# A change to a kernel

A Trainium2 kernel in raw Bass. Each change is traced through the code before it is run; then its result is given, and at the end why.

## The inputs

From the reference program:

~~~python
kernel_name = 'mk_conv_preact_d2_conv_nchw192_665ca9'
~~~

The reference program's inputs, by name, type and shape:

~~~text
x: float32 [16, 192, 32, 32]
L0_conv_ln_w: float32 [192]
L0_conv_ln_b: float32 [192]
L0_conv_w_up: float32 [192, 768]
L0_conv_b_up: float32 [768]
L0_conv_conv_k: float32 [384, 4]
L0_conv_conv_b: float32 [384]
L0_conv_w_q: float32 [384, 384]
L0_conv_w_k: float32 [384, 384]
L0_conv_w_i: float32 [1152, 12]
L0_conv_b_i: float32 [12]
L0_conv_w_f: float32 [1152, 12]
L0_conv_b_f: float32 [12]
L0_conv_skip: float32 [384]
L0_conv_mh_w: float32 [384]
L0_conv_mh_b: float32 [384]
L0_conv_w_down: float32 [384, 192]
L0_conv_b_down: float32 [192]
L0_conv_w_lin: float32 [192, 192]
L0_conv_b_lin: float32 [192]
L0_conv_conv2_w: float32 [192, 192, 3, 3]
L0_conv_conv2_b: float32 [192]
L0_conv_bn_g: float32 [192]
L0_conv_bn_b: float32 [192]
L1_conv_norm1_w: float32 [192]
L1_conv_norm1_b: float32 [192]
L1_conv_in_proj_w: float32 [902, 192]
L1_conv_conv_w: float32 [512, 4]
L1_conv_conv_b: float32 [512]
L1_conv_dt_bias: float32 [6]
L1_conv_A_log: float32 [6]
L1_conv_D_skip: float32 [6]
L1_conv_ssm_norm_w: float32 [384]
L1_conv_out_proj_w: float32 [192, 384]
L1_conv_norm2_w: float32 [192]
L1_conv_norm2_b: float32 [192]
L1_conv_ffn_w1: float32 [384, 192]
L1_conv_ffn_b1: float32 [384]
L1_conv_ffn_w2: float32 [192, 384]
L1_conv_ffn_b2: float32 [192]
~~~

## The kernel

This version passes the check below. Parts that the changes do not touch are left out, as marked.

~~~python
from contextlib import ExitStack
import concourse.bass as bass
from concourse import mybir
F32 = mybir.dt.float32
BF16 = mybir.dt.bfloat16
ALU = mybir.AluOpType
ACT = mybir.ActivationFunctionType
AX = mybir.AxisListType.X
B, C, HW = 16, 192, 32
T = HW * HW
CH = C // 2
INNER = 2 * C
G3 = INNER // 128
NT = T // 512
L = 128
NCH = T // L
# ... lines 17 to 34 left out
    at, out = 0, {}
# ... lines 36 to 44 left out
    def __init__(self, sem, per_image, unit=1):
        self.sem, self.per_image, self.unit = sem, per_image, unit
    def at(self, image, count):
        return (image * self.per_image + count) * self.unit
def later(image):
    return not (isinstance(image, int) and image == 0)
class Own:
    def __init__(self, sem):
        self.sem, self.count, self.per_image, self.image, self.before = sem, 0, 0, 0, 0
# ... lines 54 to 61 left out
    def step(self):
        self.count += 1
        return 1
    def value(self):
        return self.before + self.image * self.per_image + self.count
def over_images(eng, own, body, after=None, first=2):
# ... lines 68 to 79 left out
def layer0(nc, ctx, d, shared):
    def sb(name, shape, dt=F32):
        return ctx.enter_context(nc.sbuf_tensor(name, shape, dt))
    def signal(name, per_image, unit=1):
        return Signal(ctx.enter_context(nc.semaphore(name)), per_image, unit)
    bank = shared["bank"]
# ... lines 86 to 90 left out
    Wup = sb("Wup", [CH, 2, 2 * INNER])
    Wq = sb("Wq", [128, G3, INNER])
    Wk = sb("Wk", [128, G3, INNER])
# ... lines 94 to 101 left out
    arena = sb("arena", [128, NCH * NH0 * V0 + 2 * (NCH // 2) * INNER])
    w_num, w_dd = NCH * NH0 * V0, NCH // 2 * INNER
# ... lines 104 to 112 left out
    WT = arena[:, ATS["b_sel0"][1]:ATS["b_sel0"][1] + 2 * G3 * INNER].rearrange("p (c n) -> p c n", c=2 * G3)
# ... lines 114 to 122 left out
    KT = sb("KT", [128, 2, INNER])
# ... lines 124 to 207 left out
    own_v = Own(ctx.enter_context(nc.semaphore("vector_own")))
# ... lines 209 to 216 left out
    in_half = lambda k: slice(NORM[k][0] % 4 * INNER, (NORM[k][1] - NORM[k][0] // 4 * 4) * INNER)
# ... lines 218 to 249 left out
    def _(pool):
# ... lines 251 to 260 left out
        def body(i):
# ... lines 262 to 264 left out
            nc.gpsimd.tensor_tensor(X2[:, :, :], X2[:, :, :], XG[:, :, :], ALU.add).then_inc(rx_ready.sem, 1)
# ... lines 266 to 270 left out
            for c in range(NCH):
                for g in range(G3):
# ... lines 273 to 281 left out
                    if 2 <= j < 2 + G3:
                        nc.gpsimd.tensor_scalar(XA[:, j - 2, :], XA[:, j - 2, :], w128("skip", j - 2), w128("mh_b", j - 2),
                                                ALU.mult, ALU.add).then_inc(u_ready.sem, 1)
# ... lines 285 to 519 left out
    def _(act):
        A = nc.scalar.activation
# ... lines 522 to 532 left out
        def body(i, rest=True):
# ... lines 534 to 546 left out
            act.wait_ge(own_a.sem, own_a.value())
            for n in range(NT):
                A(RS[:, span(n)], RS[:, span(n)], ACT.Exp, scale=-0.5).then_inc(rs_ready.sem, 1)
            if has_conv:
                conv_out(i - 1, 1)
            for n in range(NT):
                act.wait_ge(hn_ready.sem, hn_ready.at(i, n + 1))
                for c in range(2):
                    A(H[:, c, span(n)], H[:, c, span(n)], ACT.Identity,
                      bias=w96("ln_b", c), scale=w96("ln_w", c)).then_inc(h_ready.sem, 1)
# ... lines 557 to 578 left out
            for c in range(NCH):
                act.wait_ge(vt_mm.sem, vt_mm.at(i, c + 1))
                A(heads(VE[:, c, :], V0)[:, :, 0:DH0], heads(bank[4 + c % 2][:, 0:INNER], DH0), ACT.Copy).then_inc(vt_evac.sem, 1)
# ... lines 582 to 589 left out
            act.wait_ge(own_a.sem, own_a.value())
            A(R[:, 2, :], R[:, 0, :], ACT.Abs).then_inc(own_a.sem, own_a.step())
            act.wait_ge(own_a.sem, own_a.value())
            A(R[:, 2, :], R[:, 2, :], ACT.Exp, scale=-1.0).then_inc(own_a.sem, own_a.step())
            act.wait_ge(own_a.sem, own_a.value())
            A(R[:, 2, :], R[:, 2, :], ACT.Ln, bias=1.0).then_inc(row_i.sem, 1)
            def queries(w):
                act.wait_ge(qk_mm.sem, qk_mm.at(i, w + 1))
                A(Q[:, w // 2, span(w % 2)], bank[w % 4][:, :], ACT.Copy).then_inc(q_evac.sem, 1)
            for w in range(4):
                queries(w)
            for part in range(3):
# ... lines 602 to 606 left out
                A(AB3[p, :, :], AB[p, :, :], ACT.Copy).then_inc(part_cast.sem, 1)
# ... lines 608 to 612 left out
            def keys(c):
# ... lines 614 to 616 left out
                A(KT[:, c % 2, :], bank[7][:, 0:INNER], ACT.Copy).then_inc(kt_evac.sem, 1)
# ... lines 618 to 644 left out
    def _(dve):
        V = nc.vector
# ... lines 647 to 658 left out
        def body(i, rest=True):
# ... lines 660 to 668 left out
            dve.wait_ge(own_v.sem, own_v.value())
# ... lines 670 to 674 left out
            dve.wait_ge(own_v.sem, own_v.value())
            V.tensor_tensor(gs[:, :, 2], gs[:, :, 0], gs[:, :, 6], ALU.subtract).then_inc(own_v.sem, own_v.step())
            dve.wait_ge(own_v.sem, own_v.value())
            V.tensor_tensor(gs[:, :, 2], gs[:, :, 2], gs[:, :, 2], ALU.mult).then_inc(gn_dev.sem, 1)
            dve.wait_ge(gn_var.sem, gn_var.at(i, 1))
            V.scalar_tensor_tensor(gs[:, :, 3], bank[6][0:CH, 8:10], GN_EPS, gs[:, :, 7],
                                   ALU.add, ALU.add).then_inc(gn_sum.sem, 1)
# ... lines 682 to 704 left out
            dve.wait_ge(own_v.sem, own_v.value())
            if later(i):
                dve.wait_ge(hT_evac.sem, hT_evac.at(i - 1, 6))
            for g in range(G3):
# ... lines 709 to 712 left out
                V.tensor_scalar(XA[:, g, :], XIN[:, g, 0:T], w128("conv_k", 4 * g), w128("conv_b", g),
                                ALU.mult, ALU.add).then_inc(own_v.sem, own_v.step())
                for t in range(1, TAPS):
                    dve.wait_ge(own_v.sem, own_v.value())
                    ins = V.scalar_tensor_tensor(
                        XA[:, g, :], XIN[:, g, t:t + T], w128("conv_k", 4 * g + t), XA[:, g, :], ALU.mult, ALU.add)
# ... lines 719 to 725 left out
            dve.wait_ge(own_v.sem, own_v.value())
            V.tensor_tensor_scan(R[:, 2, :], reset, R[:, 3, :], 0.0, ALU.mult, ALU.add).then_inc(own_v.sem, own_v.step())
            V.memset(MX[:, 0:1], 0.0).then_inc(own_v.sem, own_v.step())
            V.tensor_tensor_scan(MX[:, 1:1 + T], R[:, 3, :], R[:, 1, :], 0.0, ALU.add, ALU.max).then_inc(own_v.sem, own_v.step())
            dve.wait_ge(own_v.sem, own_v.value())
# ... lines 731 to 735 left out
            V.tensor_tensor(by_chunk(R[:, 0, :]), by_chunk(AB[0:12, 1, :]), spread(MX[:, 0:T:L]), ALU.add).then_inc(own_v.sem, own_v.step())
            V.tensor_tensor(by_chunk(R[:, 3, :]), by_chunk(AB[0:12, 0, :]),
                            spread(AB[0:12, 1, L - 1::L]), ALU.add).then_inc(row_gx.sem, 1)
# ... lines 739 to 756 left out
            def state(c):
# ... lines 758 to 768 left out
                for g in range(G3):
                    o = slice(g * HG * V0, (g + 1) * HG * V0)
                    ins = V.scalar_tensor_tensor(ST[:, o], ST[:, o], DEC[:, g, c:c + 1], TC[:, o], ALU.mult, ALU.add)
# ... lines 772 to 779 left out
            def total(c):
# ... lines 781 to 784 left out
                else:
                    dve.wait_ge(inter_used.sem, inter_used.at(i, c))
                    V.tensor_tensor(out, bank[6][:, 0:NH0 * V0], TI[:, :], ALU.add).then_inc(num_done.sem, 1)
# ... lines 788 to 793 left out
            def center(k):
# ... lines 795 to 798 left out
                dve.wait_ge(own_v.sem, own_v.value())
# ... lines 800 to 802 left out
                V.scalar_tensor_tensor(dd, sm[:, 1, at].unsqueeze(2).broadcast_to([128, n, DH0]),
                                       -1.0 / DH0, num[:, :, 0:DH0], ALU.mult, ALU.add).then_inc(dd_ready.sem, 1)
            def spread_of(k):
# ... lines 806 to 808 left out
                dve.wait_ge(own_v.sem, own_v.value())
                V.scalar_tensor_tensor(sm[:, 2, at], sm[:, 1, at], 1.0 / DH0, sm[:, 0, at],
                                       ALU.mult, ALU.add).then_inc(arg_ready.sem, 1)
            def normalise(k):
                dve.wait_ge(rho_ready.sem, rho_ready.at(i, k + 1))
                at, n, num, dd, _ = views(k)
                V.tensor_tensor(dd, dd, sm[:, 3, at].unsqueeze(2).broadcast_to([128, n, DH0]),
                                ALU.mult).then_inc(hn_tok.sem, 1)
            def gate(half):
                dve.wait_ge(u_ready.sem, u_ready.at(i, 3))
                for g in range(G3):
# ... lines 820 to 822 left out
                    V.scalar_tensor_tensor(TZ[:, :], bank[hT_bank[half * G3 + g]][:, :], w128("mh_w", g),
                                           XA[:, g, span(half)], ALU.mult, ALU.add).then_inc(hT_evac.sem, 1)
# ... lines 825 to 827 left out
            for c in range(NCH):
# ... lines 829 to 845 left out
                if 2 <= c <= 5:
                    normalise(c - 2)
# ... lines 848 to 851 left out
            normalise(4)
            spread_of(5)
            normalise(5)
# ... lines 855 to 860 left out
            for w in range(4):
                m, n = w // 2, w % 2
                dve.wait_ge(down_mm.sem, down_mm.at(i, w + 1))
                V.scalar_tensor_tensor(
                    YP[:, m, 1 + 16 * n:17 + 16 * n, 1:1 + HW], bank[w][0:CH, :].rearrange("p (r s) -> p r s", s=HW),
                    w96("b_down", m), X2[:, m, span(n)].rearrange("p (r s) -> p r s", s=HW), ALU.add, ALU.add).then_inc(y_done.sem, 1)
        over_images(dve, own_v, body, lambda i: body(i, rest=False))
def layer1(nc, ctx, d, shared, out):
    def sb(name, shape, dt=F32):
        return ctx.enter_context(nc.sbuf_tensor(name, shape, dt))
    def signal(name, per_image, unit=1):
        return Signal(ctx.enter_context(nc.semaphore(name)), per_image, unit)
    bank = shared["bank"]
# ... lines 874 to 876 left out
    KX = INNER + NS
    Win = sb("Win", [CH, 2, 2 * INNER + 2 * NS + NH1])
    Wout = sb("Wout", [128, G3, C])
    Wf1 = sb("Wf1", [CH, 2, INNER])
# ... lines 881 to 901 left out
    ZT = sb("ZT", [128, NCH, INNER])
    XT = sb("XT", [128, NCH, KX])
    XD = sb("XD", [128, 2, INNER])
    XW = sb("XW", [128, 2, INNER])
# ... lines 906 to 914 left out
    ST = sb("m_ST", [NS, INNER])
    TI = sb("m_TI", [128, INNER])
    YT = sb("YT", [128, NCH, INNER])
    JK = sb("JK", [128, INNER])
    SS = sb("SS", [128, NCH])
    RR = sb("RR", [128, NCH])
# ... lines 921 to 927 left out
    yt = YT[:, :, :].rearrange("p c n -> p (c n)")
# ... lines 929 to 935 left out
    setup = signal("m_setup", 0)
    n_setup = 11
    y_loaded = signal("y_loaded", 1, 16)
    x_loaded = signal("m_x_loaded", 1, 16)
    y_scaled = signal("y_scaled", 2)
    y_leaky = signal("y_leaky", 1)
    x1_ready = signal("x1_ready", 1)
    gn_stats = signal("m_gn_stats", 1)
    gn_mean = signal("m_gn_mean", 1)
    gn_dev = signal("m_gn_dev", 1)
    gn_var = signal("m_gn_var", 1)
    gn_sum = signal("m_gn_sum", 1)
    gn_rstd = signal("m_gn_rstd", 1)
    xg_ready = signal("m_xg_ready", 2)
    ln2 = {n: signal(f"ln2_{n}", c) for n, c in
           [("mean", 2), ("d", 2), ("sq", 2), ("var", 2), ("ln", 2), ("rs", 2), ("hn", 2), ("h", 4)]}
    ht_mm = signal("ht_mm", 4)
    ht_evac = signal("ht_evac", 4)
    hv_ready = signal("hv_ready", 1)
    hr_ready = signal("hr_ready", 1)
    ht_ready = signal("ht_ready", NCH)
    u_stored = signal("u_stored", 2, 16)
    u_loaded = signal("u_loaded", 1, 16)
    in_mm = signal("in_mm", 18)
    in_evac = signal("in_evac", 18)
    conv_done = signal("m_conv_done", XBC_T)
    xs_ready = signal("xs_ready", 5)
    row_sp = signal("row_sp", 1)
    cu_ready = signal("cu_ready", 1)
    part_cast = signal("m_part_cast", 3)
    part_left = signal("m_part_left", 2)
    row_w = signal("row_w", 1)
    row_we = signal("row_we", 1)
    g_ready = signal("g_ready", 2)
    w_ready = signal("w_ready", 1)
    dg_ready = signal("dg_ready", 1)
    gw_mm = signal("m_gw_mm", 2)
    gt_ready = signal("m_gt_ready", 2)
    xt_mm = signal("xt_mm", NCH)
    xt_evac = signal("xt_evac", NCH)
    xd_ready = signal("xd_ready", NCH)
    xw_ready = signal("xw_ready", NCH)
    xu_ready = signal("xu_ready", NCH)
    s_mm = signal("s_mm", NCH)
    e_mm = signal("e_mm", 2 * NCH)
    x_exp = signal("m_x_exp", 2 * NCH)
    p_ready = signal("m_p_ready", 2 * NCH)
    state_mm = signal("m_state_mm", NCH - 1)
    st_ready = signal("m_st_ready", NCH - 1)
    o_mm = signal("m_o_mm", NCH)
# ... lines 986 to 992 stand in the diff
    rr_ready = signal("rr_ready", NCH)
    yn_ready = signal("yn_ready", NCH)
    gT_mm = signal("gT_mm", NCH)
    gT_evac = signal("gT_evac", NCH)
    out_mm = signal("out_mm", 4)
    xf_ready = signal("xf_ready", 4)
    xf_copied = signal("xf_copied", 2)
    xs_added = signal("xs_added", 1)
    xx_ready = signal("xx_ready", 4)
    xx_moved = signal("xx_moved", 1)
    f1_mm = signal("f1_mm", 6)
    f1_evac = signal("f1_evac", 6)
    f2_mm = signal("f2_mm", 4)
    out_ready = signal("out_ready", 4)
    stored = signal("stored", 1, 16)
    own_v = Own(ctx.enter_context(nc.semaphore("m_vector_own")))
    own_f = Own(ctx.enter_context(nc.semaphore("m_vector_front_own")))
    own_a = Own(ctx.enter_context(nc.semaphore("m_scalar_own")))
    block_ctx = ctx.enter_context(nc.Block())
    x_in = d["x"].rearrange("b (c p) h w -> b p c (h w)", p=CH)
    x_out = out.rearrange("b (c p) h w -> b p c (h w)", p=CH)
    u_by_token = d["u"].rearrange("b (g c p n) -> b g p c n", g=2, p=128, n=C)
    u_by_channel = d["u"].rearrange("b (c p t) -> b p c t", c=2, t=T)
    y_in = d["yc"].rearrange("b p (c t) -> b p c t", c=2)
    span = lambda n: slice(n * 512, (n + 1) * 512)
    chunk = lambda c: slice(c * L, (c + 1) * L)
    heads = lambda ap: ap.rearrange("p (h v) -> p h v", v=DH1)
    has_main = lambda k: not (isinstance(k, int) and k < 1)
    has_back = lambda k: not (isinstance(k, int) and k < 2)
    in_order = (8, 9, 6, 7, 0, 1, 2, 3, 4, 5) + tuple(range(10, 18))
    in_bank = tuple(n % 4 for n in range(10)) + (4, 5, 2, 3, 0, 1, 4, 5)
    def tile_rows(w):
        return (slice(INNER + (w // 2) * 128, INNER + (w // 2 + 1) * 128) if w < 8
                else slice(2 * INNER + 2 * NS, 2 * INNER + 2 * NS + NH1))
    @block_ctx.sync
    def _(sp):
        loads = [
            (Win[:, :, :], d["w_in"].rearrange("(c p) n -> p c n", p=CH)),
            (Wout[:, :, :], d["w_out"].rearrange("(c p) n -> p c n", p=128)),
            (Wf1[:, :, :], d["w_f1"].rearrange("(c p) n -> p c n", p=CH)),
            (Wf2[:, :, :], d["w_f2"].rearrange("(c p) n -> p c n", p=128)),
            (n1[:, :, :], d["norm1"].rearrange("p (k n) -> p k n", k=2)),
            (sel[:, :], d["select"][0:96, ATS["a_sel1"][0]:ATS["b_sel1"][1]]),
        ]
        for dst, src in loads:
            sp.dma_start(dst, src).then_inc(loaded.sem, 16)
        assert len(loads) == 6
        def store(i):
            sp.wait_ge(out_ready.sem, out_ready.at(i, 4))
            sp.dma_start(x_out[i], OUT[:, :, :]).then_inc(stored.sem, 16)
# ... lines 1043 to 1047 left out
                if later(k):
                    sp.wait_ge(conv_done.sem, conv_done.at(k - 1, XBC_T))
                sp.dma_start(XL, x_in[k]).then_inc(x_loaded.sem, 16)
            if has_back(k):
                store(k - 2)
            if front:
                for g in range(2):
                    sp.wait_ge(ht_ready.sem, ht_ready.at(k, NCH // 2 * (g + 1)))
                    sp.dma_start(u_by_token[k][g], HT[:, g, :, :]).then_inc(u_stored.sem, 16)
                sp.wait_ge(u_stored.sem, u_stored.at(k, 2))
                if later(k):
                    sp.wait_ge(in_mm.sem, in_mm.at(k - 1, 18))
                sp.dma_start(U[:, :, :], u_by_channel[k]).then_inc(u_loaded.sem, 16)
        over_images(sp, None, body, lambda k: body(k, False), first=3)
        store(B - 1)
        sp.wait_ge(stored.sem, stored.at(B - 1, 1))
    @block_ctx.gpsimd
    def _(pool):
        pool.memset(CU3[:, :], 0.0).then_inc(setup.sem, 1)
        pool.memset(GWD[:, :], 0.0).then_inc(setup.sem, 1)
        pool.memset(XBC[:, :, 0:PAD], 0.0).then_inc(setup.sem, 1)
        pool.memset(ones[:, :], 1.0).then_inc(setup.sem, 1)
        rsqrt = lambda o, x: nc.gpsimd.tensor_tensor(
            o, x, eps[0:x.shape[0], 1:2].broadcast_to(list(x.shape)), ALU.pow)
        ffn_bias = shared["w96_pair"]("ffn_b2").unsqueeze(2).broadcast_to([CH, 2, T])
        pool.wait_ge(setup.sem, n_setup - 2)
        rsqrt(bns[:, :, 3], bns[:, :, 2]).then_inc(setup.sem, 1)
        pool.wait_ge(setup.sem, n_setup)
        def body(k, front=True):
            i = k - 1
            if has_back(k):
                pool.wait_ge(ln2["var"].sem, ln2["var"].at(k - 2, 2))
                pool.wait_ge(xx_ready.sem, xx_ready.at(k - 2, 4))
                nc.gpsimd.tensor_tensor(OUT[:, :, :], XX[:, :, :], ffn_bias, ALU.add).then_inc(xx_moved.sem, 1)
            if has_main(k):
                if has_back(k):
                    pool.wait_ge(xx_moved.sem, xx_moved.at(k - 2, 1))
                pool.wait_ge(xg_ready.sem, xg_ready.at(i, 2))
                nc.gpsimd.tensor_tensor(XX[:, :, :], X1[:, :, :], XG[:, :, :], ALU.add).then_inc(xs_added.sem, 1)
            if front:
                if has_main(k):
                    pool.wait_ge(xs_added.sem, xs_added.at(i, 1))
                pool.wait_ge(y_leaky.sem, y_leaky.at(k, 1))
                pool.wait_ge(x_loaded.sem, x_loaded.at(k, 1))
                nc.gpsimd.tensor_tensor(X1[:, :, :], Y0[:, :, :], XL, ALU.add).then_inc(x1_ready.sem, 1)
                pool.wait_ge(gn_sum.sem, gn_sum.at(k, 1))
                rsqrt(gs[:, :, 5], gs[:, :, 3]).then_inc(gn_rstd.sem, 1)
            if not has_main(k):
                pool.wait_ge(hv_ready.sem, hv_ready.at(k, 1))
                rsqrt(hmv[:, :, 3], hmv[:, :, 2]).then_inc(hr_ready.sem, 1)
                return
# ... lines 1099 to 1104 stand in the diff
                    pool.wait_ge(gt_ready.sem, gt_ready.at(i, 1))
                x = heads(XT[:, c, 0:INNER])
                by_head = lambda ap: ap.unsqueeze(2).broadcast_to([128, NH1, DH1])
                if c >= 2:
                    pool.wait_ge(o_mm.sem, o_mm.at(i, c - 1))
                    pool.wait_ge(state_mm.sem, state_mm.at(i, c - 1))
                nc.gpsimd.tensor_tensor(heads(XD[:, c % 2, :]), x, by_head(GT[:, c, 12:18]), ALU.mult).then_inc(xd_ready.sem, 1)
                nc.gpsimd.tensor_tensor(heads(XW[:, c % 2, :]), x, by_head(GT[:, c, 6:12]), ALU.mult).then_inc(xw_ready.sem, 1)
# ... lines 1113 to 1128 stand in the diff
        pool.wait_ge(ln2["var"].sem, ln2["var"].at(B - 1, 2))
        pool.wait_ge(xx_ready.sem, xx_ready.at(B - 1, 4))
        nc.gpsimd.tensor_tensor(OUT[:, :, :], XX[:, :, :], ffn_bias, ALU.add).then_inc(xx_moved.sem, 1)
    @block_ctx.tensor
    def _(pe):
        mm = nc.tensor.matmul
        pe.wait_ge(loaded.sem, 6 * 16)
        pe.wait_ge(setup.sem, n_setup)
        def average(i, kind, src, ready, count):
            b = 4 if kind == "mean" else 6
            for n in range(NT):
                pe.wait_ge(ready.sem, ready.at(i, count if kind == "mean" else n + 1))
                for c in range(2):
                    last = mm(bank[b + n][0:CH, :], mean_w[0:CH, :], src[:, c, span(n)], start=(c == 0), stop=(c == 1))
                last.then_inc(ln2[kind].sem, 1)
        def ffn1(p, taken):
            pe.wait_ge(ln2["h"].sem, ln2["h"].at(p, 4))
            for w in range(6):
                m, n = w // 2, w % 2
                if taken and w < 4:
                    pe.wait_ge(in_evac.sem, in_evac.at(p + 1, taken - 5 + w))
                if w >= 4:
                    pe.wait_ge(f1_evac.sem, f1_evac.at(p, w - 3))
                for c in range(2):
                    last = mm(bank[(taken + w) % 4][:, :], Wf1[:, c, m * 128:(m + 1) * 128], H2[:, c, span(n)],
                              start=(c == 0), stop=(c == 1))
                last.then_inc(f1_mm.sem, 1)
        def ffn2(p, part, taken):
            pe.wait_ge(f1_evac.sem, f1_evac.at(p, 6))
            for w in (2 * part, 2 * part + 1):
                m, n = w // 2, w % 2
                for c in range(G3):
                    last = mm(bank[(taken + 6 + w) % 4][0:CH, :], Wf2[:, c, m * CH:(m + 1) * CH], F[:, c, span(n)],
                              start=(c == 0), stop=(c == 2))
                last.then_inc(f2_mm.sem, 1)
        def group_mean(k):
            pe.wait_ge(gn_stats.sem, gn_stats.at(k, 1))
            if has_main(k):
                pe.wait_ge(in_evac.sem, in_evac.at(k - 1, 18))
            mm(bank[5][0:CH, 0:4], group[0:CH, :], gs[:, :, 0:2], start=True, stop=True).then_inc(gn_mean.sem, 1)
        def group_spread(k):
            pe.wait_ge(gn_dev.sem, gn_dev.at(k, 1))
            mm(bank[5][0:CH, 8:10], group[0:CH, :], gs[:, :, 2], start=True, stop=True).then_inc(gn_var.sem, 1)
        def by_token(k, q):
            pe.wait_ge(xg_ready.sem, xg_ready.at(k, 2))
            if has_main(k):
                pe.wait_ge(xt_evac.sem, xt_evac.at(k - 1, q + 3))
            elif q:
                pe.wait_ge(ht_evac.sem, ht_evac.at(k, q))
            for j in range(4):
                c, half = 2 * q + j // 2, j % 2
                last = nc.tensor.transpose(bank[7][:, CH * j:CH * j + CH], XG[:, half, chunk(c)], ident[0:CH, 0:CH])
            last.then_inc(ht_mm.sem, 1)
        def body(k, front=True):
# ... lines 1183 to 1189 left out
            def project(first, last_one):
                for pos in range(first, last_one):
# ... lines 1192 to 1202 left out
                    for c in range(2):
# ... lines 1204 to 1207 left out
                        else:
                            last = mm(b[:, 0:INNER], U[:, c, chunk(w - 10)], Win[:, c, 0:INNER], **flags)
# ... lines 1210 to 1236 left out
            def tokens(c):
# ... lines 1238 to 1246 left out
                nc.tensor.transpose(bank[7][:, INNER:KX], BS[:, chunk(c)], ident[0:NS, 0:NS]).then_inc(xt_mm.sem, 1)
# ... lines 1248 to 1266 left out
            def state(c):
# ... lines 1268 to 1272 left out
                mm(bank[6][0:NS, 0:INNER], XT[:, c, INNER:KX], XW[:, c % 2, :], start=True, stop=True).then_inc(state_mm.sem, 1)
            def outputs(c):
                pe.wait_ge(xd_ready.sem, xd_ready.at(i, c + 1))
                if c:
                    pe.wait_ge(o_used.sem, o_used.at(i, c))
# ... lines 1278 to 1284 left out
            def inter(c):
# ... lines 1286 to 1288 left out
                mm(bank[5][:, 0:INNER], CS[:, chunk(c)], ST[:, :], start=True, stop=True).then_inc(inter_mm.sem, 1)
            def by_channel(c):
                pe.wait_ge(yn_ready.sem, yn_ready.at(i, c + 1))
# ... lines 1292 to 1297 left out
                for g in range(G3):
                    last = nc.tensor.transpose(bank[7][:, g * L:(g + 1) * L], YT[:, c, 128 * g:128 * g + 128], ident)
# ... lines 1300 to 1344 left out
    def _(act):
        A = nc.scalar.activation
# ... lines 1347 to 1355 left out
        def deviations(i, dst):
# ... lines 1357 to 1359 left out
            for n in range(NT):
                act.wait_ge(ln2["ln"].sem, ln2["ln"].at(i, n + 1))
                A(dst[:, span(n)], dst[:, span(n)], ACT.Exp, scale=-0.5).then_inc(ln2["rs"].sem, 1)
        def affine(i, buf, w, b):
            for n in range(NT):
                act.wait_ge(ln2["hn"].sem, ln2["hn"].at(i, n + 1))
                for c in range(2):
                    A(buf[:, c, span(n)], buf[:, c, span(n)], ACT.Identity,
                        bias=w96(b, c), scale=w96(w, c)).then_inc(ln2["h"].sem, 1)
# ... lines 1369 to 1373 left out
        def by_token(k, q):
            act.wait_ge(ht_mm.sem, ht_mm.at(k, q + 1))
            A(HT[:, q // 2, 2 * (q % 2):2 * (q % 2) + 2, :], bank[7][:, 0:2 * C]
              .rearrange("p (c n) -> p c n", c=2), ACT.Copy).then_inc(ht_evac.sem, 1)
        def body(k, front=True):
            i, p = k - 1, k - 2
            if front:
                act.wait_ge(y_loaded.sem, y_loaded.at(k, 1))
                for c in range(2):
                    A(Y0[:, c, :], Y0[:, c, :], ACT.Identity, bias=bns[:, c, 5:6], scale=bns[:, c, 4:5]).then_inc(y_scaled.sem, 1)
# ... lines 1384 to 1388 left out
            def projected(first, last_one):
                for pos in range(first, last_one):
# ... lines 1391 to 1393 left out
                    if w < 8:
                        A(XBC[:, w // 2, PAD + (w % 2) * 512:PAD + (w % 2 + 1) * 512], b[:, :], ACT.Copy).then_inc(in_evac.sem, 1)
                    elif w < 10:
                        A(R[:, 0, span(w % 2)], b[0:NH1, :], ACT.Identity, bias=rows("dt_bias")[0:NH1, :]).then_inc(in_evac.sem, 1)
                    else:
                        A(ZT[:, w - 10, :], b[:, 0:INNER], ACT.Silu).then_inc(in_evac.sem, 1)
            def cast(part):
# ... lines 1401 to 1405 left out
                A(CU3[q, :], CU[q, :], ACT.Copy).then_inc(part_cast.sem, 1)
# ... lines 1407 to 1415 left out
            projected(6, 7)
            act.wait_ge(own_a.sem, own_a.value())
            A(R[:, 1, :], R[:, 1, :], ACT.Exp, scale=-1.0).then_inc(own_a.sem, own_a.step())
            projected(7, 8)
            act.wait_ge(own_a.sem, own_a.value())
            A(R[:, 1, :], R[:, 1, :], ACT.Ln, bias=1.0).then_inc(row_sp.sem, 1)
            projected(8, 10)
            cast(0)
            if has_back(k):
                deviations(p, RS2)
            A(GWD[64:64 + NH1, :], R[:, 0, :], ACT.Copy).then_inc(g_ready.sem, 1)
            A(GWD[0:NH1, :], CU[0:NH1, :], ACT.Exp).then_inc(g_ready.sem, 1)
            act.wait_ge(row_w.sem, row_w.at(i, 1))
            A(R[:, 1, :], R[:, 1, :], ACT.Exp).then_inc(row_we.sem, 1)
            projected(10, 13)
            cast(1)
            projected(13, 14)
            if has_back(k):
                affine(p, H2, "norm2_w", "norm2_b")
            projected(14, 18)
            cast(2)
            act.wait_ge(conv_done.sem, conv_done.at(i, 1))
            A(BS[:, :], CV[0:NS, 3, :], ACT.Silu).then_inc(xs_ready.sem, 1)
            A(CS[:, :], CV[NS:2 * NS, 3, :], ACT.Silu).then_inc(xs_ready.sem, 1)
            for g in range(2):
                act.wait_ge(conv_done.sem, conv_done.at(i, g + 2))
                A(CV[:, g, :], CV[:, g, :], ACT.Silu).then_inc(xs_ready.sem, 1)
            if has_back(k):
                inner(p, 18)
            act.wait_ge(conv_done.sem, conv_done.at(i, 4))
            A(CV[:, 2, :], CV[:, 2, :], ACT.Silu).then_inc(xs_ready.sem, 1)
            act.wait_ge(xg_ready.sem, xg_ready.at(i, 2))
            for c in range(2):
                A(XF[:, c, :], XG[:, c, :], ACT.Copy).then_inc(xf_copied.sem, 1)
            def tokens(c):
                act.wait_ge(xt_mm.sem, xt_mm.at(i, c + 1))
                A(XT[:, c, :], bank[7][:, 0:KX], ACT.Copy).then_inc(xt_evac.sem, 1)
            def exps(c):
                for r in range(2):
                    j = 2 * c + r
                    act.wait_ge(e_mm.sem, e_mm.at(i, j + 1))
                    if j >= 2:
                        act.wait_ge(p_ready.sem, p_ready.at(i, j - 1))
                    else:
                        act.wait_ge(w_ready.sem, w_ready.at(i, 1))
                    A(XB[:, r, :], bank[2 + r][:, 0:HB * L], ACT.Exp).then_inc(x_exp.sem, 1)
            def square_sum(c):
                act.wait_ge(y_gated.sem, y_gated.at(i, c + 1))
                if c:
                    act.wait_ge(ss_ready.sem, ss_ready.at(i, c))
                A(JK[:, :], YT[:, c, :], ACT.Square, accum_out=SS[:, c:c + 1]).then_inc(ss_ready.sem, 1)
# ... lines 1467 to 1472 stand in the diff
            for c in range(NCH):
                if c + 1 < NCH:
                    exps(c + 1)
                if c + 2 < NCH:
                    tokens(c + 2)
                if c >= 1:
# ... lines 1479 to 1489 stand in the diff
            affine(p, H2, "norm2_w", "norm2_b")
            inner(p, 0)
        over_images(act, None, body, lambda k: body(k, False), first=3)
        last_back(B - 1)
    @block_ctx.vector
    def _(dve):
        V = nc.vector
        dve.wait_ge(loaded.sem, 6 * 16)
        for c in range(2):
            V.bn_aggr(bns[:, c, 0:2], bn[:, c, :]).then_inc(own_v.sem, own_v.step())
        dve.wait_ge(own_v.sem, own_v.value())
        V.tensor_scalar(bns[:, :, 2], bns[:, :, 1], GN_EPS, None, ALU.add).then_inc(own_v.sem, own_v.step())
        dve.wait_ge(own_v.sem, own_v.value())
        for g in range(G3):
            ins = V.tensor_scalar(Wout[:, g, :], Wout[:, g, :], w128("ssm_w", g), None, ALU.mult)
            ins.then_inc(*((own_v.sem, own_v.step()) if g else (setup.sem, 1)))
        V.tensor_copy(identb[:, :], ident).then_inc(setup.sem, 1)
        V.tensor_copy(maskb[:, :, :], cst("causal").unsqueeze(1).broadcast_to([128, HB, L])).then_inc(setup.sem, 1)
        V.tensor_copy(a_sel[:, :, :], sel[:, 0:NH1 * L].rearrange("p (g n) -> p g n", g=2)).then_inc(setup.sem, 1)
        dve.wait_ge(setup.sem, n_setup - 2)
        dve.wait_ge(setup.sem, n_setup - 1)
        V.tensor_copy(b_sel[:, :, :], sel[:, NH1 * L:].rearrange("p (g n) -> p g n", g=NH1)).then_inc(own_v.sem, own_v.step())
        V.tensor_scalar(rows("A_log")[0:NH1, :], R[:, 0, 0:1], -1.0, None, ALU.mult).then_inc(own_v.sem, own_v.step())
        V.tensor_tensor(bns[:, :, 4], bns[:, :, 3], shared["w96_pair"]("bn_g"), ALU.mult).then_inc(own_v.sem, own_v.step())
        dve.wait_ge(own_v.sem, own_v.value())
        V.tensor_tensor(bns[:, :, 3], bns[:, :, 0], bns[:, :, 4], ALU.mult).then_inc(own_v.sem, own_v.step())
        dve.wait_ge(own_v.sem, own_v.value())
        V.tensor_tensor(bns[:, :, 5], shared["w96_pair"]("bn_b"), bns[:, :, 3], ALU.subtract).then_inc(setup.sem, 1)
        dve.wait_ge(setup.sem, n_setup)
        def deviate(i, src, dst):
            for n in range(NT):
                dve.wait_ge(ln2["mean"].sem, ln2["mean"].at(i, n + 1))
                V.tensor_tensor(dst[:, :, span(n)], src[:, :, span(n)],
                                  bank[4 + n][0:CH, :].unsqueeze(1).broadcast_to([CH, 2, 512]),
                                  ALU.subtract).then_inc(ln2["d"].sem, 1)
        def scale(i, buf, rs):
            for n in range(NT):
                dve.wait_ge(ln2["rs"].sem, ln2["rs"].at(i, n + 1))
                V.tensor_tensor(buf[:, :, span(n)], buf[:, :, span(n)],
                                  rs[:, span(n)].unsqueeze(1).broadcast_to([CH, 2, 512]), ALU.mult).then_inc(ln2["hn"].sem, 1)
        def group_stats(k):
            dve.wait_ge(x1_ready.sem, x1_ready.at(k, 1))
            for c in range(2):
                for n in range(NT):
                    V.bn_stats(gst[:, c, 6 * n:6 * n + 6], X1[:, c, span(n)]).then_inc(own_f.sem, own_f.step())
            dve.wait_ge(own_f.sem, own_f.value())
            V.memset(gs[:, 0, 3:4], 0.0).then_inc(own_f.sem, own_f.step())
            V.bn_aggr(gs[:, 0, 0:2], gst[:, 0, :]).then_inc(own_f.sem, own_f.step())
            V.bn_aggr(gs[:, 1, 0:2], gst[:, 1, :]).then_inc(gn_stats.sem, 1)
        def group_deviation(k):
            dve.wait_ge(gn_mean.sem, gn_mean.at(k, 1))
            V.tensor_copy(gs[:, :, 6:8], bank[5][0:CH, 0:4].rearrange("p (c s) -> p c s", c=2)).then_inc(own_f.sem, own_f.step())
            dve.wait_ge(own_f.sem, own_f.value())
            V.tensor_tensor(gs[:, :, 2], gs[:, :, 0], gs[:, :, 6], ALU.subtract).then_inc(own_f.sem, own_f.step())
            dve.wait_ge(own_f.sem, own_f.value())
            V.tensor_tensor(gs[:, :, 2], gs[:, :, 2], gs[:, :, 2], ALU.mult).then_inc(gn_dev.sem, 1)
        def group_variance(k):
            dve.wait_ge(gn_var.sem, gn_var.at(k, 1))
            V.scalar_tensor_tensor(gs[:, :, 3], bank[5][0:CH, 8:10], GN_EPS, gs[:, :, 7],
                                   ALU.add, ALU.add).then_inc(gn_sum.sem, 1)
# ... lines 1550 to 1561 left out
        def token_moments(k, q):
            dve.wait_ge(own_f.sem, own_f.value())
# ... lines 1564 to 1566 left out
        def token_center(k, q):
            dve.wait_ge(own_f.sem, own_f.value())
# ... lines 1569 to 1571 left out
            if q == 3:
                V.tensor_scalar(hmv[:, :, 2], hmv[:, :, 1], GN_EPS, None, ALU.add).then_inc(hv_ready.sem, 1)
        def token_norm(k, g):
            dve.wait_ge(own_f.sem, own_f.value())
            dve.wait_ge(hr_ready.sem, hr_ready.at(k, 1))
            for c in range(4 * g, 4 * g + 4):
                V.scalar_tensor_tensor(ht(c), ht(c), hmv[:, c, 3:4], n1[:, 1, :],
                                       ALU.mult, ALU.add).then_inc(ht_ready.sem, 1)
        def finish(p, taken):
            dve.wait_ge(xx_moved.sem, xx_moved.at(p, 1))
            for w in range(4):
                m, n = w // 2, w % 2
                dve.wait_ge(f2_mm.sem, f2_mm.at(p, w + 1))
                V.tensor_tensor(OUT[:, m, span(n)], bank[(taken + 6 + w) % 4][0:CH, :], OUT[:, m, span(n)], ALU.add).then_inc(out_ready.sem, 1)
        def body(k, front=True):
# ... lines 1587 to 1608 left out
            def convolve(g):
# ... lines 1610 to 1614 left out
                V.tensor_scalar(CV[:, g, :], XBC[:, g, 0:T], w128("m_conv_w", 4 * g), w128("m_conv_b", g),
                                ALU.mult, ALU.add).then_inc(own_v.sem, own_v.step())
                for t in range(1, TAPS):
                    dve.wait_ge(own_v.sem, own_v.value())
                    ins = V.scalar_tensor_tensor(
                        CV[:, g, :], XBC[:, g, t:t + T], w128("m_conv_w", 4 * g + t), CV[:, g, :], ALU.mult, ALU.add)
# ... lines 1621 to 1630 left out
            V.scalar_tensor_tensor(R[:, 0, :], R[:, 0, :], 0.0, R[:, 1, :], ALU.max, ALU.add).then_inc(own_v.sem, own_v.step())
            dve.wait_ge(own_v.sem, own_v.value())
            V.tensor_scalar(R[:, 1, :], R[:, 0, :], rows("A_log")[0:NH1, :], None, ALU.mult).then_inc(own_v.sem, own_v.step())
            dve.wait_ge(own_v.sem, own_v.value())
            V.tensor_tensor_scan(CU[0:NH1, :], reset, R[:, 1, :], 0.0, ALU.mult, ALU.add).then_inc(cu_ready.sem, 1)
            dve.wait_ge(cu_ready.sem, cu_ready.at(i, 1))
            by_chunk = lambda ap: ap.rearrange("p (c l) -> p c l", l=L)
            V.scalar_tensor_tensor(by_chunk(R[:, 1, :]), by_chunk(CU[0:NH1, :]), -1.0,
                                   CU[0:NH1, L - 1::L].unsqueeze(2).broadcast_to([NH1, NCH, L]),
                                   ALU.mult, ALU.add).then_inc(row_w.sem, 1)
            convolve(0)
            split(0)
            dve.wait_ge(g_ready.sem, g_ready.at(i, 2))
            V.tensor_tensor(DG[:, :, :], GWD[0:NH1, L - 1::L].unsqueeze(2).broadcast_to([NH1, NCH, NH1]),
                            ident[0:NH1, 0:NH1].unsqueeze(1).broadcast_to([NH1, NCH, NH1]), ALU.mult).then_inc(dg_ready.sem, 1)
            dve.wait_ge(row_we.sem, row_we.at(i, 1))
            V.tensor_tensor(GWD[32:32 + NH1, :], R[:, 1, :], R[:, 0, :], ALU.mult).then_inc(w_ready.sem, 1)
            if has_back(k):
                scale(p, H2, RS2)
            split(1)
            convolve(1)
            convolve(2)
            if front:
                group_stats(k)
                group_deviation(k)
            if has_back(k):
                finish(p, 18)
            if front:
                group_variance(k)
            dve.wait_ge(gw_mm.sem, gw_mm.at(i, 2))
            V.tensor_copy(GT[:, :, :], bank[6][:, 0:18 * NCH].rearrange("p (c n) -> p c n", c=NCH)).then_inc(gt_ready.sem, 1)
            V.tensor_copy(DEC[:, :, :], bank[6][0:NS, 256:256 + NH1 * NCH].rearrange("p (c n) -> p c n", c=NCH)).then_inc(gt_ready.sem, 1)
            def weigh(c):
                for r in range(2):
                    j = 2 * c + r
                    dve.wait_ge(x_exp.sem, x_exp.at(i, j + 1))
                    if j >= 4:
                        dve.wait_ge(o_mm.sem, o_mm.at(i, c - 1))
                    V.tensor_tensor(PB[:, j % 4, :].rearrange("p (h t) -> p h t", t=L),
                                    XB[:, r, :].rearrange("p (h t) -> p h t", t=L),
                                    bank[c % 2][:, 0:L].unsqueeze(1).broadcast_to([128, HB, L]), ALU.mult).then_inc(p_ready.sem, 1)
            def state(c):
                dve.wait_ge(state_mm.sem, state_mm.at(i, c + 1))
                if c == 0:
                    if later(i):
                        dve.wait_ge(inter_mm.sem, inter_mm.at(i - 1, NCH - 1))
                    V.tensor_copy(ST[:, :], bank[6][0:NS, 0:INNER]).then_inc(st_ready.sem, 1)
                    return
                dve.wait_ge(inter_mm.sem, inter_mm.at(i, c))
                dve.wait_ge(st_ready.sem, st_ready.at(i, c))
                V.tensor_tensor(heads(ST[:, :]), heads(ST[:, :]),
                                DEC[:, c, :].unsqueeze(2).broadcast_to([NS, NH1, DH1]), ALU.mult).then_inc(own_v.sem, own_v.step())
                dve.wait_ge(own_v.sem, own_v.value())
# ... lines 1684 to 1713 stand in the diff
            for c in range(NCH):
                if c < NCH - 1:
# ... lines 1716 to 1723 stand in the diff
                    if 2 <= c <= 5:
                        token_moments(k, c - 2)
                    if 3 <= c <= 5:
                        token_center(k, c - 3)
                    if c == 5:
                        token_center(k, 3)
                    if c == 7:
                        token_norm(k, 0)
                total(c)
                if c >= 1:
                    mean_square(c - 1)
# ... lines 1735 to 1742 stand in the diff
                n, m = w // 2, w % 2
                dve.wait_ge(out_mm.sem, out_mm.at(i, w + 1))
                V.tensor_tensor(XF[:, m, span(n)], bank[w][0:CH, :], XF[:, m, span(n)], ALU.add).then_inc(xf_ready.sem, 1)
                V.tensor_tensor(XX[:, m, span(n)], bank[w][0:CH, :], XX[:, m, span(n)], ALU.add).then_inc(xx_ready.sem, 1)
        def last_back(p):
            deviate(p, XF, H2)
            scale(p, H2, RS2)
            finish(p, 0)
        over_images(dve, None, body, lambda k: body(k, False), first=3)
        last_back(B - 1)
def program(nc, d, out):
    with ExitStack() as ctx:
        def sb(name, shape, dt=F32):
            return ctx.enter_context(nc.sbuf_tensor(name, shape, dt))
        bank = [ctx.enter_context(nc.psum_tensor(f"bank{n}", [128, 512], F32)) for n in range(8)]
        w96, w128, rows, consts = (sb("col96", [CH, W96]), sb("col128", [128, W128]), sb("rows_sb", [12, 4]),
                                   sb("consts_sb", [128, WC]))
        shared = {
            "bank": bank, "consts": consts, "eps": sb("eps", [128, 2]), "bn": sb("bn", [CH, 2, B * 12]),
            "w96_sb": w96, "w128_sb": w128, "rows_sb": rows, "n_setup0": 21,
            "setup_done": Signal(ctx.enter_context(nc.semaphore("setup_done")), 0),
            "w96": lambda n, c: w96[:, AT96[n][0] + c:AT96[n][0] + c + 1],
            "w96_pair": lambda n: w96[:, AT96[n][0]:AT96[n][1]],
            "w128": lambda n, c, k=1: w128[:, AT128[n][0] + c:AT128[n][0] + c + k],
            "rows": lambda n: rows[:, ROWS.index(n):ROWS.index(n) + 1],
            "cst": lambda n: consts[:, ATC[n][0]:ATC[n][1]],
        }
        d["yc"] = nc.dram_tensor("yc", (B, CH, 2 * T), F32, kind=d.get("yc_kind", "Internal")).ap()
        d["u"] = nc.dram_tensor("u", (B, C * T), F32, kind="Internal").ap()
        with ExitStack() as ctx0:
            layer0(nc, ctx0, d, shared)
        if "yc_kind" not in d:
            with ExitStack() as ctx1:
                layer1(nc, ctx1, d, shared, out)
def constants():
    import numpy as np
    c = {n: np.zeros((128, w), np.float32) for n, w in (CONSTS | SELECT).items()}
    c["ident"][:] = np.eye(128)
    s, t = np.arange(128)[:, None], np.arange(L)[None, :]
    c["causal"][:] = np.where(s <= t, 0.0, -1e30)
    v = c["block"].reshape(128, HG, V0)
    for h in range(HG):
        v[DH0 * h:DH0 * h + DH0, h] = 1.0
    size = C // 32
    for p in range(CH):
        c["group"][p, p // size * size:p // size * size + size] = 1.0 / size
    c["mean"][:CH] = 1.0 / C
    e = c["expand"].reshape(128, G3, 128)
    a0, b0 = c["a_sel0"].reshape(128, G3, HG, L), c["b_sel0"].reshape(128, NH0, 128)
    for h in range(NH0):
# ... lines 1793 to 1805 left out
def laid_out(q):
# ... lines 1807 to 1822 left out
    gate = np.zeros((3 * INNER, 44), f)
# ... lines 1824 to 1849 left out
~~~

## The check

Each version is built for the chip and then run in the instruction-level simulator with its race detector on. The run must end, and the outputs must be finite and agree with the reference within bounds. A version can fail by a data race, a semaphore race, a deadlock, NaN or inf, wrong values, a read of memory that it has not written, or a refusal by the build. The simulator fills memory that was never written with NaN and refuses most reads of bytes that still belong to an earlier tile. The race detector takes semaphore waits and drains, with what follows from them, as order. Queue order serves between TensorE's matmuls and transposes, except in the row-tile case below; on another engine it does not order a compute instruction's write after an earlier compute instruction's read, whatever the distance. It also counts as data races, when nothing orders them, two engines on one PSUM bank and 32-partition quadrant, reads included; two matmuls from different row tiles of one tiling mode into one bank and quadrant; and two Pool instructions in which different Q7 cores both read or both write the same 16 partitions, the cores being counted from each operand's start partition. A wait on an engine's compute instruction covers its earlier compute instructions. Most reads of SBUF or PSUM bytes last written under another tensor's name are refused, padding included.

## Change 1, to the kernel above

~~~diff
--- before.py
+++ after.py
@@ -986,7 +986,7 @@
     inter_mm = signal("m_inter_mm", NCH - 1)
     inter_used = signal("m_inter_used", NCH - 1)
     o_used = signal("o_used", NCH)
-    y_summed = signal("y_summed", NCH - 2)
+    y_summed = signal("y_summed", NCH)
     y_gated = signal("y_gated", NCH)
     ss_ready = signal("ss_ready", NCH)
     ms_ready = signal("ms_ready", NCH)
@@ -1099,6 +1099,11 @@
             def reciprocal(c):
                 pool.wait_ge(ms_ready.sem, ms_ready.at(i, c + 1))
                 rsqrt(RR[:, c:c + 1], SS[:, c:c + 1]).then_inc(rr_ready.sem, 1)
+            def gated(c):
+                pool.wait_ge(o_used.sem, o_used.at(i, c + 1))
+                nc.gpsimd.tensor_tensor(YT[:, c, :], YT[:, c, :], XT[:, c, 0:INNER], ALU.add).then_inc(y_summed.sem, 1)
+                pool.wait_ge(y_summed.sem, y_summed.at(i, c + 1))
+                nc.gpsimd.tensor_tensor(YT[:, c, :], YT[:, c, :], ZT[:, c, :], ALU.mult).then_inc(y_gated.sem, 1)
             for c in range(NCH):
                 pool.wait_ge(xt_evac.sem, xt_evac.at(i, c + 1))
                 if c == 0:
@@ -1113,16 +1118,13 @@
                 pool.wait_ge(xw_ready.sem, xw_ready.at(i, c + 1))
                 nc.gpsimd.tensor_tensor(x, x, by_head(w128("D", 0, NH1)), ALU.mult).then_inc(xu_ready.sem, 1)
                 if c >= 1:
-                    if c == 1:
-                        pool.wait_ge(o_used.sem, o_used.at(i, 1))
-                    else:
-                        pool.wait_ge(y_summed.sem, y_summed.at(i, c - 1))
-                    nc.gpsimd.tensor_tensor(YT[:, c - 1, :], YT[:, c - 1, :], ZT[:, c - 1, :], ALU.mult).then_inc(y_gated.sem, 1)
+                    gated(c - 1)
                 if c >= 2:
                     reciprocal(c - 2)
                 if c == 6 and front:
                     pool.wait_ge(hv_ready.sem, hv_ready.at(k, 1))
                     rsqrt(hmv[:, :, 3], hmv[:, :, 2]).then_inc(hr_ready.sem, 1)
+            gated(NCH - 1)
             reciprocal(NCH - 2)
             reciprocal(NCH - 1)
         over_images(pool, None, body, lambda k: body(k, False), first=3)
@@ -1467,6 +1469,9 @@
             def channels(c):
                 act.wait_ge(gT_mm.sem, gT_mm.at(i, c + 1))
                 A(GC[:, :, chunk(c)], bank[7][:, 0:INNER].rearrange("p (g t) -> p g t", g=G3), ACT.Copy).then_inc(gT_evac.sem, 1)
+            def normalise(c):
+                act.wait_ge(rr_ready.sem, rr_ready.at(i, c + 1))
+                A(YT[:, c, :], YT[:, c, :], ACT.Copy, scale=RR[:, c:c + 1]).then_inc(yn_ready.sem, 1)
             tokens(0)
             exps(0)
             tokens(1)
@@ -1479,11 +1484,16 @@
                     square_sum(c - 1)
                 if c < 4 and front:
                     by_token(k, c)
+                if c >= 2:
+                    normalise(c - 2)
                 if c >= 3:
                     channels(c - 3)
             square_sum(NCH - 1)
-            for c in range(NCH - 3, NCH):
-                channels(c)
+            channels(NCH - 3)
+            normalise(NCH - 2)
+            normalise(NCH - 1)
+            channels(NCH - 2)
+            channels(NCH - 1)
         def last_back(p):
             squares(p, H2, SQ2)
             deviations(p, RS2)
@@ -1684,30 +1694,19 @@
                 V.tensor_tensor(ST[:, :], ST[:, :], bank[6][0:NS, 0:INNER], ALU.add).then_inc(st_ready.sem, 1)
             def total(c):
                 if c:
+                    dve.wait_ge(o_used.sem, o_used.at(i, c))
                     dve.wait_ge(inter_mm.sem, inter_mm.at(i, c))
                     V.tensor_tensor(heads(TI[:, :]), heads(bank[5][:, 0:INNER]),
                                     GT[:, c, 0:6].unsqueeze(2).broadcast_to([128, NH1, DH1]), ALU.mult).then_inc(inter_used.sem, 1)
                 dve.wait_ge(o_mm.sem, o_mm.at(i, c + 1))
                 if c == 0:
-                    dve.wait_ge(xu_ready.sem, xu_ready.at(i, 1))
-                    V.tensor_tensor(YT[:, c, :], bank[4][:, 0:INNER], XT[:, c, 0:INNER], ALU.add).then_inc(o_used.sem, 1)
+                    V.tensor_copy(YT[:, c, :], bank[4][:, 0:INNER]).then_inc(o_used.sem, 1)
                     return
                 dve.wait_ge(inter_used.sem, inter_used.at(i, c))
                 V.tensor_tensor(YT[:, c, :], bank[4][:, 0:INNER], TI[:, :], ALU.add).then_inc(o_used.sem, 1)
-                dve.wait_ge(o_used.sem, o_used.at(i, c + 1))
-                dve.wait_ge(xu_ready.sem, xu_ready.at(i, c + 1))
-                if c < NCH - 1:
-                    V.tensor_tensor(YT[:, c, :], YT[:, c, :], XT[:, c, 0:INNER], ALU.add).then_inc(y_summed.sem, 1)
-                    return
-                V.tensor_tensor(YT[:, c, :], YT[:, c, :], XT[:, c, 0:INNER], ALU.add).then_inc(own_v.sem, own_v.step())
-                dve.wait_ge(own_v.sem, own_v.value())
-                V.tensor_tensor(YT[:, c, :], YT[:, c, :], ZT[:, c, :], ALU.mult).then_inc(y_gated.sem, 1)
             def mean_square(c):
                 dve.wait_ge(ss_ready.sem, ss_ready.at(i, c + 1))
                 V.tensor_scalar(SS[:, c:c + 1], SS[:, c:c + 1], 1.0 / INNER, 1e-5, ALU.mult, ALU.add).then_inc(ms_ready.sem, 1)
-            def normalise(c):
-                dve.wait_ge(rr_ready.sem, rr_ready.at(i, c + 1))
-                V.tensor_scalar(YT[:, c, :], YT[:, c, :], RR[:, c:c + 1], None, ALU.mult).then_inc(yn_ready.sem, 1)
             weigh(0)
             if front:
                 group_norm(k)
@@ -1716,8 +1715,6 @@
                     state(c)
                 if c + 1 < NCH:
                     weigh(c + 1)
-                if c >= 2:
-                    normalise(c - 2)
                 if front:
                     if 1 <= c <= 4:
                         token_stats(k, c - 1)
@@ -1735,8 +1732,6 @@
                 if front and c == 7:
                     token_norm(k, 1)
             mean_square(NCH - 1)
-            normalise(NCH - 2)
-            normalise(NCH - 1)
             dve.wait_ge(xf_copied.sem, xf_copied.at(i, 2))
             dve.wait_ge(xs_added.sem, xs_added.at(i, 1))
             for w in range(4):
~~~

### Trace

1. Inventory of the diff.
- `y_summed` goes from 6 to 8 counts per image.
- Pool gains `gated(c)`: wait `o_used`, YT += XT (inc `y_summed`), wait `y_summed`, YT *= ZT (inc `y_gated`).
- The Pool loop calls `gated(c - 1)`, and `gated(NCH - 1)` follows the loop.
- ScalarE gains `normalise(c)`: wait `rr_ready`, scale YT by RR (inc `yn_ready`). It is called in the loop after `by_token`, with 6 and 7 in the tail between `channels(5)` and `channels(6)`.
- VectorE `total(c)` gains a wait on `o_used.at(i, c)`. Chunk 0 becomes a copy of bank 4. The XT add, the chunk 7 ZT product and the `xu_ready` waits leave.
- VectorE loses `normalise`, in the loop and in the tail.

2. Counts per image, NCH = 8.
- `o_used`: one at c=0 plus seven, 8.
- `y_summed`: Pool calls `gated(0..6)` in the loop and `gated(7)` after it, 8, matching `signal("y_summed", NCH)`.
- `y_gated`: 8, now all from Pool; the old split between Pool and VectorE is gone.
- `yn_ready`: ScalarE c=2..7 gives normalise 0..5, the tail 6 and 7, 8 in order.
- `xu_ready` still gets 8, with no waiter in the printed lines. No semaphore here has two incrementing engines.

3. Operand legality. YT, XT, ZT and RR are SBUF tensors, so the GpSimd ban on PSUM is respected. All start at partition 0 with 128 rows, so each Q7 core keeps its own 16 partitions. The VectorE copy reads 384 fp32 of bank 4 into fp32 YT. The ScalarE op uses a [128,1] scale pointer; the Trainium skill's ScalarE page allows scale as a per-partition pointer operand and puts copy in every table set. No tensor grows.

4. Is Pool's read of XT ordered after its own `xu` product? For `gated(c-1)` in trip c, the line `pool.wait_ge(xw_ready.sem, xw_ready.at(i, c + 1))` waits on an instruction issued after xu(c-1). At c=1, xw(1) covers xu(0). At c=4, xw(4) covers xu(3). The last one differs: xu(7) is issued after the wait on xw(7). Then `gated(6)` issues its add, after xu(7), and waits `y_summed.at(i, 7)`. That wait covers xu(7) before `gated(7)` reads XT[7].

5. Inside `gated`: is YT ready? The add at c=0 waits for `o_used` 1, the VectorE copy; at c=7 for 8, the VectorE sum. The product writes YT in place after the add and waits `y_summed.at(i, c + 1)`, the add's own count. Both the read-after-write and the write-after-write close.

6. YT on ScalarE. `square_sum(c)` waits `y_gated.at(i, c + 1)` and reads YT. Later `normalise(c)` overwrites YT on the same engine, where queue order does not order a write after a read. Its wait on `rr_ready` c+1 comes from Pool `reciprocal(c)`, which waited `ms_ready`, from VectorE `mean_square(c)`, which waited `ss_ready` c+1, incremented by `square_sum(c)` itself. The chain returns to the read. RR is written by exactly that reciprocal. PE `by_channel(c)` waits `yn_ready.at(i, c + 1)` before the transpose.

7. TI. The removed block held `wait_ge(o_used.sem, o_used.at(i, c + 1))`, which ordered the TI read before the next TI write. The new wait at the top of `total(c)` is `o_used.at(i, c)`: at c=1 it waits the copy, count 1; at c=2 the sum of chunk 1, which read TI; at c=7 the sum of chunk 6. At c=1 of the next image, count 8(i+1)+1 covers the previous image's last TI read.

8. What else hung on the removed VectorE waits?
- GT is rewritten each image while Pool reads GT[6:18]. VectorE still waits `ss_ready` 8, from ScalarE after `y_gated` 8, which covers all Pool GT reads.
- VectorE's own last GT read, the TI product at c=7, is waited through `inter_used.at(i, 7)`.
- ST: state(c) keeps its waits on `inter_mm`, `st_ready` and `own_v`.
- PB: a `weigh` reusing a slot waits `o_mm`.
- `own_v` loses one step together with its wait. The Own bookkeeping bodies are left out, but `step()` and `value()` move together.
- The token functions use `own_f`; part of their bodies is left out.

9. Reuse in the next image.
- XT: ScalarE `tokens` rewrites it. ScalarE waited `y_gated` 8 in `square_sum(7)`, covering both Pool adds and xu products.
- ZT: `projected(10, 13)`, `projected(13, 14)` and `projected(14, 18)` rewrite it on ScalarE after the same wait.
- YT: `total(0)` writes it. VectorE waited `out_mm`, and its wait on the new `o_mm` also follows the old transposes in PE, which waited `yn_ready` 8.
- RR: Pool's next reciprocal waits through `ms_ready` and `ss_ready` of the new image, issued by ScalarE after its old normalises.
- SS: ScalarE writes it after waiting `rr_ready` 8, the last Pool read.
- Bank 4: PE can rewrite it only after yn 8, hence after `o_used` 8 by the chain.
- What aliases `yt` is in left-out lines; the first VectorE write and last PE read of YT keep their positions.

10. Deadlock, a middle trip c=4. Pool trip 4 issues xd, xw and xu(4), then `gated(3)` waits total(3). VectorE trip 3 needs state 3 (xw(3) from Pool trip 3), weigh(4) (exps(4) from ScalarE trip 3) and `o_mm` 4 (xd(3)). ScalarE trip 3 comes after trip 2, whose `square_sum(1)` needs Pool `gated(1)` in trip 2 and VectorE total(1), and whose `normalise(0)` needs `reciprocal(0)` in Pool trip 2, fed by `mean_square(0)` in VectorE trip 1. Every dependence points to an earlier trip. Pool's `reciprocal(2)` in trip 4 needs `mean_square(2)` in VectorE trip 3 and `square_sum(2)` in ScalarE trip 3, fed by `gated(2)` in Pool trip 3.

11. Could PE wait for `yn_ready` too early? `channels(c-3)` on ScalarE in trip c needs by_channel(c-3), whose input is `normalise(c-3)` in ScalarE trip c-1. ScalarE's bank 7 order, tokens(c+2), by_token(c), channels(c-3), is unchanged. The PE loop order is left out, but even at the head of PE trip c, yn c-2 needs only VectorE trip c-2, Pool trip c-1 and ScalarE trip c-1.

12. First and last trips. At c=0 neither `gated` nor `normalise` runs. In the tail, `channels(5)` uses `normalise(5)` of trip 7. `normalise(6)` needs `reciprocal(6)` after `gated(7)`, which needs total(7). `normalise(7)` needs `mean_square(7)`, which needs `square_sum(7)`, already issued. `channels(6)` and `channels(7)` follow. At c=6 Pool's `hv_ready` comes from VectorE trip 5, and `hr_ready` is given before `token_norm(k, 0)` in trip 7 needs it. No cycle appears.

13. Values: (bank4 + TI + XT·D)·ZT, then times RR, the same arithmetic and association as before.

14. Weighing. No fault was found. The riskiest new access is Pool's `gated(7)` read of XT[7], just written by Pool; the `y_summed.at(i, 7)` wait inside `gated(6)` closes it. ScalarE's in-place YT write is closed by `rr_ready`. What remains is the left-out code: PE order, aliases of YT and token bodies. The forecast is a pass.

Verdict before the run: it passes the check (chance of passing: 87 in 100).

### Result

The version passed the check.

## Why change 1 passed

A near version failed with a semaphore race:

~~~text
SemaphoreRace: DVE (I-9361) increments semaphore 230:y_gated from 7 to 8 and is not ordered after Activation (I-8122)'s wait for it >= 7, which can be met by Pool (I-5449) (incremented it to 7) and also by this update: on hardware the wait may pass after either.
~~~

From that version to this one (the hunks that bear on the fault; 2 others are left out):

~~~diff
--- before.py
+++ after.py
@@ -1100,4 +1100,9 @@
                 pool.wait_ge(ms_ready.sem, ms_ready.at(i, c + 1))
                 rsqrt(RR[:, c:c + 1], SS[:, c:c + 1]).then_inc(rr_ready.sem, 1)
+            def gated(c):
+                pool.wait_ge(o_used.sem, o_used.at(i, c + 1))
+                nc.gpsimd.tensor_tensor(YT[:, c, :], YT[:, c, :], XT[:, c, 0:INNER], ALU.add).then_inc(y_summed.sem, 1)
+                pool.wait_ge(y_summed.sem, y_summed.at(i, c + 1))
+                nc.gpsimd.tensor_tensor(YT[:, c, :], YT[:, c, :], ZT[:, c, :], ALU.mult).then_inc(y_gated.sem, 1)
             for c in range(NCH):
                 pool.wait_ge(xt_evac.sem, xt_evac.at(i, c + 1))
@@ -1123,4 +1125,5 @@
                     pool.wait_ge(hv_ready.sem, hv_ready.at(k, 1))
                     rsqrt(hmv[:, :, 3], hmv[:, :, 2]).then_inc(hr_ready.sem, 1)
+            gated(NCH - 1)
             reciprocal(NCH - 2)
             reciprocal(NCH - 1)
@@ -1702,11 +1705,4 @@
                 dve.wait_ge(inter_used.sem, inter_used.at(i, c))
                 V.tensor_tensor(YT[:, c, :], bank[4][:, 0:INNER], TI[:, :], ALU.add).then_inc(o_used.sem, 1)
-                if c < NCH - 1:
-                    return
-                dve.wait_ge(o_used.sem, o_used.at(i, c + 1))
-                dve.wait_ge(xu_ready.sem, xu_ready.at(i, c + 1))
-                V.tensor_tensor(YT[:, c, :], YT[:, c, :], XT[:, c, 0:INNER], ALU.add).then_inc(own_v.sem, own_v.step())
-                dve.wait_ge(own_v.sem, own_v.value())
-                V.tensor_tensor(YT[:, c, :], YT[:, c, :], ZT[:, c, :], ALU.mult).then_inc(y_gated.sem, 1)
             def mean_square(c):
                 dve.wait_ge(ss_ready.sem, ss_ready.at(i, c + 1))
~~~

`y_gated` is where this could most easily have broken. ScalarE's `square_sum(c)` waits `y_gated.at(i, c + 1)`. Such a count proves that a given chunk is done only while no other unordered increment can supply it.

In the near version Pool gave seven increments and VectorE the eighth. The message reports VectorE's update "from 7 to 8" as not ordered after Activation's wait for >= 7, which Pool's or VectorE's increment could meet. That wait is in `square_sum(6)`, which could then read YT before Pool's product for chunk 6.

The original kernel also had VectorE's last increment. There, VectorE's `normalise(5)` stood before `total(7)` in trip 7 and waited `rr_ready` 6. Pool issues `reciprocal(5)` after the product for chunk 6, so VectorE's increment followed Pool's seventh. Moving `normalise` to ScalarE takes that wait off VectorE.

This version removes VectorE's increment. `gated(NCH - 1)` makes Pool the only engine that raises `y_gated`, by 8 in each image, in chunk order. The rule comes from the message. Within `gated`, the `y_summed.at(i, c + 1)` wait orders product after add.

On a chip. No chip run of this version is shown, and a pass in the simulator leaves that open.

The trace in hindsight. Step 2 decided it: all eight `y_gated` increments come from Pool, and no semaphore it lists has two incrementing engines.

Step 10 is false in "Every dependence points to an earlier trip". Its own examples include same-trip ones: VectorE trip 3 needs `exps(4)` from ScalarE trip 3, and ScalarE trip 2 needs `gated(1)` from Pool trip 2. Order inside each trip still leaves no cycle there.

Step 8 does not list the `rr_ready` wait that VectorE lost, the one that had ordered the split increments.

Step 8 is also wrong that the `Own` bookkeeping bodies are left out: `step()` and `value()` are printed, and only lines 54 to 61 of that part are not.

Steps 8, 9, 11 and 14 touch left-out code: those lines of `Own`, token bodies, PE order and aliases of `yt`. The pass settles those doubts for the checker only.

To carry over. When work with its waits moves off an engine, check every semaphore that engine still shares with another incrementer: a removed wait may have been what ordered the two increments.
